# A change to a kernel

A Trainium2 kernel in raw Bass. Each change is traced through the code before it is run; then its result is given, and at the end why.

## The inputs

From the reference program:

~~~python
kernel_name = 'mk_flamingo_gated_d1_seqx_r4_05d586'
~~~

The reference program's inputs, by name, type and shape:

~~~text
x: float32 [16, 128, 256]
ctx_1024: float32 [16, 128, 256]
fside_BxS2_0: float32 [16, 128]
itok_BxS2_0_7: int32 [16, 128]
mask_BxS2_bf0: bool [16, 128]
g_xattn: float32 [1]
g_ffn: float32 [1]
L0_xattn_Wq: float32 [256, 256]
L0_xattn_Wk_b: float32 [8, 256, 256]
L0_xattn_Wv_b: float32 [8, 256, 256]
L0_xattn_Wo: float32 [256, 256]
L0_xattn_bo: float32 [256]
L0_ffn_w_router: float32 [256]
L0_ffn_W_qkv: float32 [768, 256]
L0_ffn_W_out: float32 [256, 256]
L0_ffn_g1: float32 [256]
L0_ffn_g2: float32 [256]
L0_ffn_W1: float32 [682, 256]
L0_ffn_W2: float32 [682, 256]
L0_ffn_W3: float32 [256, 682]
~~~

## The kernel

This version passes the check below. Parts that the changes do not touch are left out, as marked.

~~~python
import numpy as np
import concourse.bass as bass
from concourse import mybir
from contextlib import ExitStack
F32 = mybir.dt.float32
BF16 = mybir.dt.bfloat16
I32 = mybir.dt.int32
U32 = mybir.dt.uint32
U8 = mybir.dt.uint8
ALU = mybir.AluOpType
ACT = mybir.ActivationFunctionType
AX = mybir.AxisListType
P = 128
B = 16
D = 256
KC = D // P
H = 16
HD = D // H
G = 4
C = H // G
SLOT = P // G
E = 8
NTILE = B + E
DFF = 682
FC = 6
DFFP = FC * P
NEG = -float(2 ** 100)
SCALE = 1.0 / float(HD) ** 0.5
LN_EPS = 1e-5
RMS_EPS = 1e-6
# ... lines 31 to 36 stand in the diff
    with stack:
        def sb(name, shape, dt=F32):
            return stack.enter_context(nc.sbuf_tensor(name, shape, dt))
        def pair(name, shape, dt=F32):
            return [sb(f"{name}{s}", shape, dt) for s in range(NS)]
        def sem(name):
            return stack.enter_context(nc.semaphore(name))
        def sems(name, n=NS):
            return [sem(f"{name}{s}") for s in range(n)]
# ... lines 46 to 55 left out
        dve_held = sb("dve_held", [1, 1])
# ... lines 57 to 61 left out
        scan_keep = sb("scan_keep", [P, E, B])
        ones_e = sb("ones_e", [P, E])
# ... lines 64 to 75 stand in the diff
        w3_pad = sb("w3_pad", [P, FC, D])
        g1_col = sb("g1_col", [P, KC])
        g2_col = sb("g2_col", [P, KC])
# ... lines 79 to 100 left out
        expert_f = sb("expert_f", [1, NTILE])
        expert_i = sb("expert_i", [1, NTILE], I32)
        table_zero = sb("table_zero", [NTILE, P])
# ... lines 104 to 118 stand in the diff
        pow_in = pair("pow_in", [P, 2])
        pow_out = pair("pow_out", [P, 2])
        any_open = pair("any_open", [P, 1])
# ... lines 122 to 127 left out
        xn_t = pair("xn_t", [P, KC, P])
        q_t = pair("q_t", [P, C, P])
        k_t = pair("k_t", [P, C, P])
        q_aug = pair("q_aug", [P, C, P])
# ... lines 132 to 139 stand in the diff
        score = pair("score", [P, 1])
        score_wide = pair("score_wide", [P, P])
        h = pair("h", [P, D])
        h_t = pair("h_t", [P, KC, P])
        x2 = pair("x2", [P, D])
        h2 = pair("h2", [P, D])
        h2_t = pair("h2_t", [P, KC, P])
        probs_flat = [t[:, :, :, :].rearrange("p g c m -> p (g c m)") for t in probs]
# ... lines 148 to 153 stand in the diff
        def bank(s, g):
            return banks[4 * s + g]
        bucket_loaded = sem("bucket_loaded")
        small_loaded = sem("small_loaded")
        rows_loaded = sem("rows_loaded")
        weights_loaded = sem("weights_loaded")
        wkv_loaded = sem("wkv_loaded")
        pool_const = sem("pool_const")
        pool_step = sem("pool_step")
        pool_carried = sem("pool_carried")
        consts_ready = sem("consts_ready")
# ... lines 165 to 178 left out
        ctx_gathered = sems("ctx_gathered", UN)
        ctx_turned = sems("ctx_turned", UN)
        ctx_t_ready = sems("ctx_t_ready", UN)
        kv_in_psum = sems("kv_in_psum", UN)
        kv_copied = sems("kv_copied", UN)
        kv_stored = sems("kv_stored", UN)
# ... lines 185 to 188 left out
        v1_ready = sems("v1_ready")
        v2_ready = sems("v2_ready")
        x_bias_ready = sems("x_bias_ready")
        dve_step = sems("dve_step")
# ... lines 193 to 195 left out
        xn_ready = sems("xn_ready")
        xn_in_psum = sems("xn_in_psum")
        xn_t_ready = sems("xn_t_ready")
        q_in_psum = sems("q_in_psum")
        k_in_psum = sems("k_in_psum")
# ... lines 201 to 205 left out
        max_in_psum = sems("max_in_psum")
        q_aug_ready = sems("q_aug_ready")
# ... lines 208 to 216 stand in the diff
        h_ready = sems("h_ready")
        h_in_psum = sems("h_in_psum")
        h_t_ready = sems("h_t_ready")
        h2_ready = sems("h2_ready")
# ... lines 221 to 227 left out
        out_ready = sems("out_ready")
        out_stored = sems("out_stored")
        block = stack.enter_context(nc.Block())
        @block.sync
        def _(sp):
            sp.dma_start(bucket_i[:, :], bucket_t).then_inc(bucket_loaded, 16)
            sp.dma_start(wkv_sb[:, :, :, :].rearrange("p a e n -> p (a e n)"), wkv).then_inc(wkv_loaded, 16)
            sp.wait_ge(table_filled, 16 * B)
            sp.dma_start(table_rows[:, :], token_of_slot.rearrange("(t m) o -> t (m o)", m=P)).then_inc(table_loaded, 16)
            def load_x(s, it):
                sp.dma_start(x_sb[s][:, :], x[bass.ds(NS * it + s, 1), :, :].rearrange("a p d -> (a p) d")
# ... lines 239 to 261 stand in the diff
                sp.wait_ge(kv_stored[j], 16 * (NTILE // UN))
        @block.gpsimd
        def _(pool):
# ... lines 265 to 288 left out
            for g in range(G):
                ins = pool.affine_select(out=minus_one_rows[:, :], in_=minus_one_rows[:, :], compare_op=ALU.not_equal,
# ... lines 291 to 298 left out
            pool.tensor_copy(ident_b[:, :], ident[:, :]).then_inc(consts_ready, 1)
            pool.wait_ge(consts_ready, 1)
            pool.wait_ge(table_zeroed, 16)
            pool.wait_ge(slots_ready, 1)
            for b in range(B):
                pool.indirect_dma_start(out=token_of_slot, out_offset=bass.IndirectOffsetOnAxis(ap=slot_u[:, b:b + 1], axis=0),
# ... lines 305 to 332 stand in the diff
                carry(NTILE + NS * it + s)
                pool.indirect_dma_start(out=kv_raw[s][:, :], out_offset=None, in_=kv_sorted,
                                        in_offset=bass.IndirectOffsetOnAxis(ap=kv_index[s][:, 0:1], axis=0)
                                        ).then_inc(kv_gathered[s], 16)
            def spread_kv(s, it):
                pool.tensor_copy(k_pad[s][:, :, 0:HD], kv_raw[s][:, 0:D].rearrange("p (h d) -> p h d", h=H)
                                 ).then_inc(k_pad_ready[s], 1)
                pool.tensor_copy(v1[s][:, :, 0:HD], kv_raw[s][:, D:2 * D].rearrange("p (h d) -> p h d", h=H)
# ... lines 341 to 377 stand in the diff
            act.dma_start(gates_raw[:, 1:2], g_f.rearrange("(a n) -> a n", a=1).to_broadcast([P, 1])).then_inc(small_loaded, 16)
            act.dma_start(g1_col[:, :], g1).then_inc(small_loaded, 16)
# ... lines 380 to 382 left out
            act.dma_start(router_row[:, :], w_router.rearrange("(a n) -> a n", a=1).to_broadcast([P, D])).then_inc(small_loaded, 16)
            act.dma_start(bias_row[:, :], bo.rearrange("(a n) -> a n", a=1).to_broadcast([P, D])).then_inc(small_loaded, 16)
# ... lines 385 to 405 stand in the diff
                act.wait_ge(xn_in_psum[s], it + 1)
                act.activation(xn_t[s][:, :, :], three(bank(s, 0)[:, 0:D]), ACT.Copy).then_inc(xn_t_ready[s], 1)
            def copy_qk(s, u):
                act.wait_ge(q_in_psum[s], u + 1)
                act.activation(q_t[s][:, :, :], bank(s, 1)[:, :].rearrange("p (c m) -> p c m", c=C),
                               ACT.Copy).then_inc(q_t_ready[s], 1)
                act.wait_ge(k_in_psum[s], u + 1)
                act.activation(k_t[s][:, :, :], bank(s, 2)[:, :].rearrange("p (c m) -> p c m", c=C),
                               ACT.Identity, bias=minus_one_rows[:, 0:1]).then_inc(k_t_ready[s], 1)
            def copy_v(s, it):
                act.wait_ge(v_in_psum[s], it + 1)
                act.activation(v2[s][:, :, 0:HD], bank(s, 3)[:, 0:D].rearrange("p (h d) -> p h d", h=H),
                               ACT.Copy).then_inc(v2_ready[s], 1)
            def exponentials(s, u):
                act.wait_ge(scores_t_ready[s], u + 1)
# ... lines 421 to 429 stand in the diff
            def copy_h2(s, it):
                act.wait_ge(h2_in_psum[s], it + 1)
                act.activation(h2_t[s][:, :, :], three(bank(s, 0)[:, 0:D]), ACT.Copy).then_inc(h2_t_ready[s], 1)
            def tanh_half(s, it):
                act.wait_ge(ff_a_ready[s], it + 1)
# ... lines 435 to 462 stand in the diff
            pe.wait_ge(onehot_ready, 1)
            pe.matmul(banks[6][:, 0:P], before_b[:, :], onehot_b[:, :, :], start=True, stop=True)
            pe.matmul(banks[7][:, 0:P], ones_b[:, :], onehot_b[:, :, :], start=True, stop=True).then_inc(counts_ready, 1)
            pe.wait_ge(table_loaded, 16)
            pe.transpose(banks[5][:, 0:NTILE], table_rows[:, :], ident[0:NTILE, 0:NTILE]).then_inc(table_turned, 1)
            def turn(dst, src):
                for k in range(KC):
                    ins = pe.transpose(dst[:, k * P:(k + 1) * P], src[:, k * P:(k + 1) * P], ident[:, :])
                return ins
            def turn_tile(j, i):
                pe.wait_ge(ctx_gathered[j], 16 * i + 16)
                turn(banks[j % 2], tile_ctx[j]).then_inc(ctx_turned[j], 1)
# ... lines 475 to 481 stand in the diff
                                    start=(k == 0), stop=(k == KC - 1))
                ins.then_inc(kv_in_psum[j], 1)
# ... lines 484 to 490 stand in the diff
                        if j + 1 >= 2:
# ... lines 492 to 497 stand in the diff
            def project_pad(dst, w, act_t):
                for c in range(C):
                    for k in range(KC):
                        ins = pe.matmul(dst[:, c * P:(c + 1) * P], w[:, k, c * P:(c + 1) * P], act_t[:, k, :],
# ... lines 502 to 514 stand in the diff
                return m[:, :].unsqueeze(1).to_broadcast([P, C, P])
            def scores(s, u):
# ... lines 517 to 522 left out
                for c in range(C):
                    for g in range(G):
                        ins = pe.matmul(bank(s, g)[:, c * P:(c + 1) * P], head(q_t[s], c, g), head(k_t[s], c, g),
                                        start=False, stop=(c == C - 1), skip_group_check=True)
                ins.then_inc(scores_ready[s], 1)
            def turn_max(s, u):
                pe.wait_ge(max_ready[s], u + 1)
                for c in range(C):
                    ins = pe.transpose(bank(s, 0)[:, c * P:(c + 1) * P],
                                       max_pad[s][:, c, :, :].rearrange("p g w -> p (g w)"), ident[:, :])
                ins.then_inc(max_in_psum[s], 1)
            def scores_turned(s, u):
# ... lines 535 to 539 left out
                for c in range(C):
                    for g in range(G):
# ... lines 542 to 563 stand in the diff
                pe.transpose(bank(s, 0)[:, 0:P], score_wide[s][:, :], ident[:, :]).then_inc(score_in_psum[s], 1)
            def turn_h(s, it):
                pe.wait_ge(h_ready[s], it + 1)
                turn(bank(s, 3), h[s]).then_inc(h_in_psum[s], 1)
            def qkv_layer2(s, it):
                pe.wait_ge(h_t_ready[s], it + 1)
                project_pad(bank(s, 1), wq2_pad, h_t[s]).then_inc(q_in_psum[s], 1)
                project_pad(bank(s, 2), wk2_pad, h_t[s]).then_inc(k_in_psum[s], 1)
                for k in range(KC):
                    ins = pe.matmul(bank(s, 3)[:, 0:D], h_t[s][:, k, :], wv2[:, k, :], start=(k == 0), stop=(k == KC - 1))
                ins.then_inc(v_in_psum[s], 1)
            def turn_h2(s, it):
                pe.wait_ge(h2_ready[s], it + 1)
                turn(bank(s, 0), h2[s]).then_inc(h2_in_psum[s], 1)
            def ff_place(s, n, first, second):
                return (bank(s, first)[:, n * P:(n + 1) * P] if n < 4 else bank(s, second)[:, (n - 4) * P:(n - 3) * P])
            def ff_up(s, it):
                pe.wait_ge(h2_t_ready[s], it + 1)
                for w, first, second, done in ((w1_pad, 1, 2, ff_a_ready), (w2_pad, 3, 0, ff_b_ready)):
                    for n in range(FC):
                        for k in range(KC):
                            ins = pe.matmul(ff_place(s, n, first, second), w[:, k, n * P:(n + 1) * P], h2_t[s][:, k, :],
                                            start=(k == 0), stop=(k == KC - 1))
                    ins.then_inc(done[s], 1)
            def ff_down(s, it):
                pe.wait_ge(hidden_ready[s], it + 1)
                for n in range(FC):
# ... lines 591 to 636 stand in the diff
                ins = dve.tensor_scalar(onehot[:, e, :], bucket_i[:, :], float(e), None, ALU.is_equal)
            ins.then_inc(route, 1)
            dve.wait_ge(route, 1)
            dve.tensor_copy(onehot_b[:, :, :], onehot[:, :, :]).then_inc(onehot_ready, 1)
            dve.wait_ge(consts_ready, 1)
            dve.wait_ge(counts_ready, 1)
            flat = "p e b -> p (e b)"
            dve.tensor_tensor_scan(totals_scan[:, :, :].rearrange(flat), scan_keep[:, :, :].rearrange(flat),
                                   banks[7][:, 0:P], 0.0, ALU.mult, ALU.add).then_inc(route, 1)
# ... lines 646 to 668 left out
            dve.tensor_reduce(slot_f[:, :], rank[:, :, :].rearrange("p e b -> p b e"), AX.X, ALU.add).then_inc(route, 1)
            dve.wait_ge(route, 13)
            dve.tensor_copy(slot_u[:, :], slot_f[:, :]).then_inc(slots_ready, 1)
            for t in (wq_pad, wq2_pad, wk2_pad):
                dve.memset(t[:, :, :], 0.0)
            for t in (w1_pad, w2_pad):
# ... lines 675 to 681 stand in the diff
            def heads(t):
                return t.rearrange("p (h d) -> p h d", h=H)
            for k in range(KC):
# ... lines 685 to 692 left out
            dve.tensor_scalar(open_cols[:, :], pad_cols[:, :], -NEG, NEG, ALU.mult, ALU.add)
            dve.wait_ge(gates_ready, 1)
            dve.tensor_scalar(bias_row[:, :], bias_row[:, :], gates[:, 0:1], None, ALU.mult).then_inc(weights_ready, 1)
# ... lines 696 to 716 stand in the diff
                dve.memset(dve_held[:, :], 0.0)
                step(s, dve.bn_aggr(mean_var[s][:, :], stats[s][:, :]))
# ... lines 719 to 721 left out
                dve.scalar_tensor_tensor(pow_in[s][:, 1:2], pow_in[s][:, 0:1], RMS_EPS, mean_var[s][:, 1:2],
                                         ALU.mult, ALU.add).then_inc(pow_asked[s], 1)
# ... lines 724 to 741 left out
            def maxima(s, u):
                dve.wait_ge(scores_ready[s], u + 1)
                for g in range(G):
                    ins = dve.tensor_reduce(max_pad[s][:, :, g, HD], bank(s, g)[:, :].rearrange("p (c m) -> p c m", c=C),
                                            AX.X, ALU.max)
                ins.then_inc(max_ready[s], 1)
            def join_max(s, u):
                dve.wait_ge(max_in_psum[s], u + 1)
                dve.tensor_tensor(q_aug[s][:, :, :], bank(s, 0)[:, :].rearrange("p (c m) -> p c m", c=C), q_t[s][:, :, :],
# ... lines 751 to 767 stand in the diff
                                          ALU.subtract, ALU.mult))
                dve.tensor_scalar(h[s][:, :], x1[s][:, :], mean_var[s][:, 0:1], pow_out[s][:, 1:2],
                                  ALU.subtract, ALU.mult).then_inc(h_ready[s], 1)
# ... lines 771 to 774 left out
                dve.tensor_copy(score_wide[s][:, :], score[s][:, 0:1].to_broadcast([P, P])).then_inc(score_ready[s], 1)
            def rank_masks(s, it):
# ... lines 777 to 787 left out
            def residual2(s, it):
                dve.wait_ge(mixed_ready[s], 2 * it + 2)
                step(s, dve.tensor_tensor(x2[s][:, :], bank(s, 2)[:, 0:D], y[s][:, :], ALU.add))
                last_step(s)
                step(s, dve.tensor_tensor_reduce(junk[s][:, :], x2[s][:, :], x2[s][:, :], 1.0 / D, 0.0, ALU.mult,
                                                 ALU.add, score[s][:, 0:1]))
                last_step(s)
                dve.tensor_scalar(pow_in[s][:, :], score[s][:, 0:1].to_broadcast([P, 2]), RMS_EPS, None, ALU.add
                                  ).then_inc(pow_asked[s], 1)
            def normalise_x2(s, it):
                dve.wait_ge(pow_ready[s], 3 * it + 3)
                dve.tensor_scalar(h2[s][:, :], x2[s][:, :], pow_out[s][:, 0:1], None, ALU.mult).then_inc(h2_ready[s], 1)
            def swiglu(s, it):
                dve.wait_ge(tanh_ready[s], it + 1)
                dve.scalar_tensor_tensor(silu_a[s][:, 0:512], tanh_a[s][:, 0:512], 1.0, bank(s, 1)[:, :], ALU.add, ALU.mult)
                step(s, dve.scalar_tensor_tensor(silu_a[s][:, 512:DFFP], tanh_a[s][:, 512:DFFP], 1.0,
                                                 bank(s, 2)[:, 0:DFFP - 512], ALU.add, ALU.mult))
                dve.wait_ge(ff_b_ready[s], it + 1)
                last_step(s)
                dve.scalar_tensor_tensor(hidden[s][:, 0:512], bank(s, 3)[:, :], 0.5, silu_a[s][:, 0:512], ALU.mult, ALU.mult)
                dve.scalar_tensor_tensor(hidden[s][:, 512:DFFP], bank(s, 0)[:, 0:DFFP - 512], 0.5, silu_a[s][:, 512:DFFP],
                                         ALU.mult, ALU.mult).then_inc(hidden_ready[s], 1)
# ... lines 810 to 856 stand in the diff
           L0_xattn_Wv_b, L0_xattn_Wo, L0_xattn_bo, L0_ffn_w_router, L0_ffn_W_qkv, L0_ffn_W_out, L0_ffn_g1,
           L0_ffn_g2, L0_ffn_W1, L0_ffn_W2, L0_ffn_W3):
# ... lines 859 to 883 left out
~~~

## The check

Each version is built for the chip and then run in the instruction-level simulator with its race detector on. The run must end, and the outputs must be finite and agree with the reference within bounds. A version can fail by a data race, a semaphore race, a deadlock, NaN or inf, wrong values, a read of memory that it has not written, or a refusal by the build. The simulator fills memory that was never written with NaN and refuses most reads of bytes that still belong to an earlier tile.

## Change 1, to the kernel above

~~~diff
--- before.py
+++ after.py
@@ -31,6 +31,13 @@
 NS = 2
 NB = B // NS
 UN = 4
+def at_least(eng, sem, n):
+    if not (isinstance(n, int) and n == 0):
+        eng.wait_ge(sem, n)
+def turns(eng, n, body):
+    body(0)
+    with eng.Fori(1, n) as i:
+        body(i)
 def build(nc, x, ctx_in, times, times_t, bucket_t, pad, pad_t, g_x, g_f, wq, wkv, wo, bo,
           w_router, wqkv_t, wout_t, g1, g2, w1t, w2t, w3t, out):
     stack = ExitStack()
@@ -64,12 +71,12 @@
         wkv_sb = sb("wkv_sb", [P, KC, E, 2 * D])
         raw_q = sb("raw_q", [P, KC, D])
         wq_pad = sb("wq_pad", [P, KC, H * SLOT])
-        wo_sb = sb("wo_sb", [P, KC, D])
+        wo_pad = sb("wo_pad", [P, C, D])
         raw_qkv = sb("raw_qkv", [P, KC, 3 * D])
         wq2_pad = sb("wq2_pad", [P, KC, H * SLOT])
         wk2_pad = sb("wk2_pad", [P, KC, H * SLOT])
         wv2 = sb("wv2", [P, KC, D])
-        wout_sb = sb("wout_sb", [P, KC, D])
+        wout_pad = sb("wout_pad", [P, C, D])
         raw_ff = sb("raw_ff", [P, 2, KC, DFF])
         w1_pad = sb("w1_pad", [P, KC, DFFP])
         w2_pad = sb("w2_pad", [P, KC, DFFP])
@@ -104,15 +111,12 @@
         table_rows = sb("table_rows", [NTILE, P])
         table_cols = sb("table_cols", [P, NTILE], U32)
         tile_index = sb("tile_index", [P, UN], U32)
-        tile_ctx = [sb(f"tile_ctx{j}", [P, D]) for j in range(UN)]
-        tile_ctx_t = [sb(f"tile_ctx_t{j}", [P, KC, P]) for j in range(2)]
-        tile_kv = [sb(f"tile_kv{j}", [P, 2 * D]) for j in range(UN)]
         x_sb = pair("x_sb", [P, D])
         kv_index = pair("kv_index", [P, 1], U32)
         kv_raw = pair("kv_raw", [P, 2 * D])
         k_pad = pair("k_pad", [P, H, SLOT])
-        v1 = pair("v1", [P, H, HD + 1])
-        v2 = pair("v2", [P, H, HD + 1])
+        v1 = pair("v1", [P, H, SLOT])
+        v2 = pair("v2", [P, H, SLOT])
         x_bias = pair("x_bias", [P, D])
         stats = pair("stats", [P, 6])
         mean_var = pair("mean_var", [P, 2])
@@ -132,8 +136,9 @@
         max_pad = pair("max_pad", [P, C, G, SLOT])
         probs = pair("probs", [P, G, C, P])
         denom = pair("denom", [P, H])
-        attn = pair("attn", [P, D])
-        attn_t = pair("attn_t", [P, KC, P])
+        mixed_blocks = pair("mixed_blocks", [P, H, SLOT])
+        attn_blocks = pair("attn_blocks", [P, H, SLOT])
+        attn_t = pair("attn_t", [P, C, P])
         x1 = pair("x1", [P, D])
         y = pair("y", [P, D])
         junk = pair("junk", [P, D])
@@ -148,6 +153,10 @@
         tanh_a = [t[:, 0:DFFP] for t in probs_flat]
         silu_a = tanh_a
         hidden = [t[:, DFFP:2 * DFFP] for t in probs_flat]
+        tile_kv = [probs_flat[0][:, j * 2 * D:(j + 1) * 2 * D] for j in range(UN)]
+        tile_ctx = [probs_flat[1][:, j * D:(j + 1) * D] for j in range(UN)]
+        tile_ctx_t = [probs_flat[1][:, (UN + j) * D:(UN + j + 1) * D].rearrange("p (k m) -> p k m", k=KC)
+                      for j in range(2)]
         x3 = pair("x3", [P, D])
         y_out = pair("y_out", [P, D])
         banks = [stack.enter_context(nc.psum_tensor(f"bank{i}", [P, 512], F32)) for i in range(8)]
@@ -208,9 +217,8 @@
         scores_t_ready = sems("scores_t_ready")
         probs_ready = sems("probs_ready")
         pv_ready = sems("pv_ready")
-        attn_ready = sems("attn_ready")
-        attn_in_psum = sems("attn_in_psum")
         attn_t_ready = sems("attn_t_ready")
+        x1_ready = sems("x1_ready")
         mixed_ready = sems("mixed_ready")
         score_ready = sems("score_ready")
         score_in_psum = sems("score_in_psum")
@@ -239,23 +247,28 @@
                              ).then_inc(x_loaded[s], 16)
             for s in range(NS):
                 load_x(s, 0)
-            with sp.Fori(0, NTILE // UN) as i:
+            def store_tiles(i):
                 for j in range(UN):
                     sp.wait_ge(kv_copied[j], i + 1)
                     sp.dma_start(kv_sorted[bass.ds((UN * i + j) * P, P), :], tile_kv[j][:, :]).then_inc(kv_stored[j], 16)
-            def next_loads_and_store(it, more):
+            turns(sp, NTILE // UN, store_tiles)
+            def half(it, s, has_x, has_z, more):
+                if has_z:
+                    sp.wait_ge(out_ready[s], it)
+                    sp.dma_start(out[bass.ds(NS * (it - 1) + s, 1), :, :].rearrange("a p d -> (a p) d"), y_out[s][:, :]
+                                 ).then_inc(out_stored[s], 16)
+                if has_x and more:
+                    sp.wait_ge(x_bias_ready[s], it + 1)
+                    sp.wait_ge(xn_ready[s], it + 1)
+                    load_x(s, it + 1)
+            def rows(it, first=False, last=False, more=True):
                 for s in range(NS):
-                    if more:
-                        sp.wait_ge(x_bias_ready[s], it + 1)
-                        sp.wait_ge(xn_ready[s], it + 1)
-                        load_x(s, it + 1)
-                for s in range(NS):
-                    sp.wait_ge(out_ready[s], it + 1)
-                    sp.dma_start(out[bass.ds(NS * it + s, 1), :, :].rearrange("a p d -> (a p) d"), y_out[s][:, :]
-                                 ).then_inc(out_stored[s], 16)
-            with sp.Fori(0, NB - 1) as it:
-                next_loads_and_store(it, True)
-            next_loads_and_store(NB - 1, False)
+                    half(it, s, not last, not first, more)
+            rows(0, first=True)
+            with sp.Fori(1, NB - 1) as it:
+                rows(it)
+            rows(NB - 1, more=False)
+            rows(NB, last=True)
             for s in range(NS):
                 sp.wait_ge(out_stored[s], 16 * NB)
             for j in range(UN):
@@ -305,28 +318,34 @@
                                         in_=token_ids[:, b:b + 1], in_offset=None).then_inc(table_filled, 16)
             for s in range(NS):
                 pool.memset(k_pad[s][:, :, :], 0.0)
-                pool.memset(v1[s][:, :, :], 1.0)
-                pool.memset(v2[s][:, :, :], 1.0)
+                pool.memset(v1[s][:, :, :], 0.0)
+                pool.memset(v2[s][:, :, :], 0.0)
+                pool.memset(attn_blocks[s][:, :, :], 0.0)
                 pool.memset(max_pad[s][:, :, :, :], 0.0).then_inc(consts_ready, 1)
             pool.wait_ge(consts_ready, 1 + NS)
+            for s in range(NS):
+                pool.memset(v1[s][:, :, HD:HD + 1], 1.0)
+                pool.memset(v2[s][:, :, HD:HD + 1], 1.0).then_inc(consts_ready, 1)
+            pool.wait_ge(consts_ready, 1 + 2 * NS)
             pool.wait_ge(table_ready, 1)
             def hold():
                 pool.wait_ge(table_ready, 1)
             def carry(n):
-                pool.wait_ge(pool_carried, n)
+                at_least(pool, pool_carried, n)
                 pool.tensor_tensor(pool_held[:, :], neg_half[0:1, 0:1], neg_half[0:1, 0:1], ALU.add).then_inc(pool_carried, 1)
-            with pool.Fori(0, NTILE // UN) as i:
+            def gather_tiles(i):
                 hold()
                 for j in range(UN):
-                    pool.wait_ge(ctx_gathered[j], 16 * i)
+                    at_least(pool, ctx_gathered[j], 16 * i)
                 pool.tensor_copy(tile_index[:, :], table_cols[:, bass.ds(UN * i, UN)]).then_inc(index_ready, 1)
                 for j in range(UN):
                     pool.wait_ge(index_ready, i + 1)
-                    pool.wait_ge(ctx_turned[j], i)
+                    at_least(pool, ctx_turned[j], i)
                     carry(UN * i + j)
                     pool.indirect_dma_start(out=tile_ctx[j][:, :], out_offset=None, in_=ctx_in,
                                             in_offset=bass.IndirectOffsetOnAxis(ap=tile_index[:, j:j + 1], axis=0)
                                             ).then_inc(ctx_gathered[j], 16)
+            turns(pool, NTILE // UN, gather_tiles)
             def gather_kv(s, it):
                 pool.tensor_copy(kv_index[s][:, :], slot_u[:, bass.ds(NS * it + s, 1)]).then_inc(kv_index_ready[s], 1)
                 pool.wait_ge(kv_index_ready[s], it + 1)
@@ -341,37 +360,44 @@
                                  ).then_inc(v1_ready[s], 1)
             def add_bias(s, it):
                 pool.wait_ge(x_loaded[s], 16 * it + 16)
-                pool.wait_ge(mixed_ready[s], 2 * it)
+                at_least(pool, x1_ready[s], it)
                 pool.tensor_tensor(x_bias[s][:, :], x_sb[s][:, :], bias_row[:, :], ALU.add).then_inc(x_bias_ready[s], 1)
             def power(s, it, k):
+                if k == 0:
+                    at_least(pool, h2_ready[s], it)
                 pool.wait_ge(pow_asked[s], 3 * it + k + 1)
                 if k == 0:
                     pool.wait_ge(kv_gathered[s], 16 * it + 16)
-                    pool.wait_ge(k_in_psum[s], 2 * it)
-                    pool.wait_ge(pv_ready[s], 2 * it)
+                    at_least(pool, k_in_psum[s], 2 * it)
+                    at_least(pool, pv_ready[s], 2 * it)
                 pool.tensor_tensor(pow_out[s][:, :], pow_in[s][:, :], neg_half[:, :], ALU.pow).then_inc(pow_ready[s], 1)
             for j in range(UN):
                 pool.wait_ge(kv_stored[j], 16 * (NTILE // UN))
             for s in range(NS):
                 gather_kv(s, 0)
             pool.wait_ge(weights_ready, 1)
-            def rows(it, more):
-                for s in range(NS):
+            def half(it, s, has_x, y_it, more):
+                if has_x:
                     power(s, it, 0)
                     spread_kv(s, it)
                     add_bias(s, it)
-                for s in range(NS):
                     if more:
                         hold()
                         pool.wait_ge(v1_ready[s], it + 1)
                         gather_kv(s, it + 1)
-                for s in range(NS):
+                if y_it is not None:
+                    power(1 - s, y_it, 2)
+                if has_x:
                     power(s, it, 1)
-                for s in range(NS):
-                    power(s, it, 2)
-            with pool.Fori(0, NB - 1) as it:
-                rows(it, True)
-            rows(NB - 1, False)
+            def rows(it, first=False, last=False, more=True):
+                half(it, 0, not last, None if first else it - 1, more)
+                if not last:
+                    half(it, 1, True, it, more)
+            rows(0, first=True)
+            with pool.Fori(1, NB - 1) as it:
+                rows(it)
+            rows(NB - 1, more=False)
+            rows(NB, last=True)
         @block.scalar
         def _(act):
             act.dma_start(gates_raw[:, 0:1], g_x.rearrange("(a n) -> a n", a=1).to_broadcast([P, 1])).then_inc(small_loaded, 16)
@@ -385,21 +411,24 @@
             act.dma_start(time_rows[:, :], times.rearrange("(a b) t -> a (b t)", a=1).to_broadcast([P, B * P])).then_inc(rows_loaded, 16)
             act.dma_start(pad_rows[:, :], pad.rearrange("(a b) t -> a (b t)", a=1).to_broadcast([P, B * P])).then_inc(rows_loaded, 16)
             act.dma_start(raw_q[:, :, :], wq.rearrange("(k p) n -> p k n", p=P)).then_inc(weights_loaded, 16)
-            act.dma_start(wo_sb[:, :, :], wo.rearrange("(k p) n -> p k n", p=P)).then_inc(weights_loaded, 16)
             act.dma_start(raw_qkv[:, :, :], wqkv_t.rearrange("(k p) n -> p k n", p=P)).then_inc(weights_loaded, 16)
-            act.dma_start(wout_sb[:, :, :], wout_t.rearrange("(k p) n -> p k n", p=P)).then_inc(weights_loaded, 16)
             act.dma_start(raw_ff[:, 0, :, :], w1t.rearrange("(k p) n -> p k n", p=P)).then_inc(weights_loaded, 16)
             act.dma_start(raw_ff[:, 1, :, :], w2t.rearrange("(k p) n -> p k n", p=P)).then_inc(weights_loaded, 16)
             act.dma_start(w3_pad[:, 0:FC - 1, :], w3t[0:(FC - 1) * P, :].rearrange("(k p) n -> p k n", p=P)).then_inc(weights_loaded, 16)
             act.wait_ge(dve_const, 1)
+            for g in range(G):
+                for dst, src in ((wo_pad, wo), (wout_pad, wout_t)):
+                    act.dma_start(dst[SLOT * g:SLOT * g + HD, :, :],
+                                  src.rearrange("(c g j) n -> g j c n", c=C, g=G)[g]).then_inc(weights_loaded, 16)
             act.dma_start(w3_pad[0:DFF - (FC - 1) * P, FC - 1, :], w3t[(FC - 1) * P:DFF, :]).then_inc(weights_loaded, 16)
             act.wait_ge(small_loaded, 16 * 8)
             act.activation(gates[:, :], gates_raw[:, :], ACT.Tanh).then_inc(gates_ready, 1)
-            with act.Fori(0, NTILE // UN) as i:
+            def copy_tiles(i):
                 for j in range(UN):
                     act.wait_ge(ctx_turned[j], i + 1)
                     act.activation(tile_ctx_t[j % 2][:, :, :], banks[j % 2][:, 0:D].rearrange("p (k m) -> p k m", k=KC),
                                    ACT.Copy).then_inc(ctx_t_ready[j], 1)
+            turns(act, NTILE // UN, copy_tiles)
             def three(t):
                 return t.rearrange("p (k m) -> p k m", k=KC)
             def copy_xn(s, it):
@@ -421,9 +450,6 @@
                 for g in range(G):
                     act.activation(probs[s][:, g, :, :], bank(s, g)[:, :].rearrange("p (c m) -> p c m", c=C),
                                    ACT.Exp, scale=SCALE).then_inc(probs_ready[s], 1)
-            def copy_attn(s, u):
-                act.wait_ge(attn_in_psum[s], u + 1)
-                act.activation(attn_t[s][:, :, :], three(bank(s, 1)[:, 0:D]), ACT.Copy).then_inc(attn_t_ready[s], 1)
             def copy_h(s, it):
                 act.wait_ge(h_in_psum[s], it + 1)
                 act.activation(h_t[s][:, :, :], three(bank(s, 3)[:, 0:D]), ACT.Copy).then_inc(h_t_ready[s], 1)
@@ -435,28 +461,30 @@
                 act.activation(tanh_a[s][:, 0:512], bank(s, 1)[:, :], ACT.Tanh, scale=0.5)
                 act.activation(tanh_a[s][:, 512:DFFP], bank(s, 2)[:, 0:DFFP - 512], ACT.Tanh, scale=0.5
                                ).then_inc(tanh_ready[s], 1)
-            with act.Fori(0, NB) as it:
-                for s in range(NS):
+            def half(it, s, has_x, y_it):
+                t = 1 - s
+                if y_it is not None:
+                    copy_h(t, y_it)
+                    copy_qk(t, 2 * y_it + 1)
+                    copy_v(t, y_it)
+                if has_x:
                     copy_xn(s, it)
-                for s in range(NS):
                     copy_qk(s, 2 * it)
-                for s in range(NS):
+                if y_it is not None:
+                    exponentials(t, 2 * y_it + 1)
+                if has_x:
                     exponentials(s, 2 * it)
-                for s in range(NS):
-                    copy_attn(s, 2 * it)
-                for s in range(NS):
-                    copy_h(s, it)
-                for s in range(NS):
-                    copy_qk(s, 2 * it + 1)
-                    copy_v(s, it)
-                for s in range(NS):
-                    exponentials(s, 2 * it + 1)
-                for s in range(NS):
-                    copy_attn(s, 2 * it + 1)
-                for s in range(NS):
-                    copy_h2(s, it)
-                for s in range(NS):
-                    tanh_half(s, it)
+                if y_it is not None:
+                    copy_h2(t, y_it)
+                    tanh_half(t, y_it)
+            def rows(it, first=False, last=False):
+                half(it, 0, not last, None if first else it - 1)
+                if not last:
+                    half(it, 1, True, it)
+            rows(0, first=True)
+            with act.Fori(1, NB) as it:
+                rows(it)
+            rows(NB, last=True)
         @block.tensor
         def _(pe):
             pe.wait_ge(consts_ready, 1)
@@ -475,7 +503,7 @@
             def project_tile(j, i):
                 expert = nc.tensor.value_load(expert_i[0:1, bass.ds(UN * i + j, 1)], min_val=0, max_val=E - 1)
                 pe.wait_ge(ctx_t_ready[j], i + 1)
-                pe.wait_ge(kv_copied[j], i)
+                at_least(pe, kv_copied[j], i)
                 for k in range(KC):
                     ins = pe.matmul(banks[2 + j][:, :], tile_ctx_t[j % 2][:, k, :],
                                     wkv_sb[:, k, bass.ds(expert, 1), :].rearrange("p a n -> p (a n)"),
@@ -484,7 +512,7 @@
             pe.wait_ge(wkv_loaded, 16)
             pe.wait_ge(experts_ready, 1)
             pe.wait_ge(table_ready, 1)
-            with pe.Fori(0, NTILE // UN) as i:
+            def tiles(i):
                 turn_tile(0, i)
                 for j in range(UN):
                     if j + 1 < UN:
@@ -492,6 +520,7 @@
                             pe.wait_ge(ctx_t_ready[j - 1], i + 1)
                         turn_tile(j + 1, i)
                     project_tile(j, i)
+            turns(pe, NTILE // UN, tiles)
             def turn_xn(s, it):
                 pe.wait_ge(xn_ready[s], it + 1)
                 turn(bank(s, 0), xn[s]).then_inc(xn_in_psum[s], 1)
@@ -502,13 +531,13 @@
                                         start=(k == 0), stop=(k == KC - 1))
                 return ins
             def q_and_k_layer1(s, it):
-                pe.wait_ge(xn_t_ready[s], it + 1)
-                project_pad(bank(s, 1), wq_pad, xn_t[s]).then_inc(q_in_psum[s], 1)
                 pe.wait_ge(k_pad_ready[s], it + 1)
                 for c in range(C):
                     ins = pe.transpose(bank(s, 2)[:, c * P:(c + 1) * P],
                                        k_pad[s][:, G * c:G * c + G, :].rearrange("p g w -> p (g w)"), ident[:, :])
                 ins.then_inc(k_in_psum[s], 1)
+                pe.wait_ge(xn_t_ready[s], it + 1)
+                project_pad(bank(s, 1), wq_pad, xn_t[s]).then_inc(q_in_psum[s], 1)
             def head(t, c, g):
                 return t[SLOT * g:SLOT * g + SLOT, c, :]
             def four(m):
@@ -542,22 +571,17 @@
                         ins = pe.matmul(bank(s, g)[:, c * P:(c + 1) * P], head(k_t[s], c, g), head(q_aug[s], c, g),
                                         start=False, stop=(c == C - 1), skip_group_check=True)
                 ins.then_inc(scores_t_ready[s], 1)
-            def weigh_values(s, u, v, v_sem, n):
-                pe.wait_ge(v_sem[s], n)
+            def weigh_values(s, u, v):
                 for g in range(G):
                     pe.wait_ge(probs_ready[s], G * u + g + 1)
                     for c in range(C):
-                        hh = G * c + g
-                        ins = pe.matmul(bank(s, 0)[:, hh * (HD + 1):(hh + 1) * (HD + 1)], probs[s][:, g, c, :],
-                                        v[s][:, hh, :], start=True, stop=True)
+                        ins = pe.matmul(bank(s, 0)[SLOT * g:SLOT * g + SLOT, c * P:(c + 1) * P], v[s][:, G * c + g, :],
+                                        probs[s][:, g, c, :], start=True, stop=True)
                 ins.then_inc(pv_ready[s], 1)
-            def turn_attn(s, u):
-                pe.wait_ge(attn_ready[s], u + 1)
-                turn(bank(s, 1), attn[s]).then_inc(attn_in_psum[s], 1)
             def mix_heads(s, u, w):
                 pe.wait_ge(attn_t_ready[s], u + 1)
-                for k in range(KC):
-                    ins = pe.matmul(bank(s, 2)[:, 0:D], attn_t[s][:, k, :], w[:, k, :], start=(k == 0), stop=(k == KC - 1))
+                for c in range(C):
+                    ins = pe.matmul(bank(s, 2)[:, 0:D], attn_t[s][:, c, :], w[:, c, :], start=(c == 0), stop=(c == C - 1))
                 ins.then_inc(mixed_ready[s], 1)
             def turn_score(s, it):
                 pe.wait_ge(score_ready[s], it + 1)
@@ -591,46 +615,56 @@
                     ins = pe.matmul(bank(s, 1)[:, 0:D], hidden[s][:, n * P:(n + 1) * P], w3_pad[:, n, :],
                                     start=(n == 0), stop=(n == FC - 1))
                 ins.then_inc(ff_ready[s], 1)
-            def attention(it, layer):
-                u = 2 * it + layer
-                for s in range(NS):
-                    if layer == 1:
-                        pe.wait_ge(v2_ready[s], it + 1)
-                    scores(s, u)
-                for s in range(NS):
-                    turn_max(s, u)
-                    scores_turned(s, u)
-                for s in range(NS):
-                    if layer == 0:
-                        weigh_values(s, u, v1, v1_ready, it + 1)
-                    else:
-                        weigh_values(s, u, v2, v2_ready, it + 1)
-                for s in range(NS):
-                    turn_attn(s, u)
-                for s in range(NS):
-                    mix_heads(s, u, wo_sb if layer == 0 else wout_sb)
             pe.wait_ge(weights_ready, 1)
-            pe.wait_ge(consts_ready, 1 + NS)
-            with pe.Fori(0, NB) as it:
-                for s in range(NS):
+            pe.wait_ge(consts_ready, 1 + 2 * NS)
+            def half(it, s, has_x, y_it, has_z):
+                t = 1 - s
+                has_y = y_it is not None
+                if has_y:
+                    turn_h(t, y_it)
+                    turn_score(t, y_it)
+                    qkv_layer2(t, y_it)
+                if has_z:
+                    ff_down(s, it - 1)
+                if has_x:
                     turn_xn(s, it)
-                for s in range(NS):
                     q_and_k_layer1(s, it)
-                attention(it, 0)
-                for s in range(NS):
-                    turn_score(s, it)
-                    turn_h(s, it)
-                for s in range(NS):
-                    qkv_layer2(s, it)
-                attention(it, 1)
-                for s in range(NS):
-                    turn_h2(s, it)
-                for s in range(NS):
-                    ff_up(s, it)
-                for s in range(NS):
-                    ff_down(s, it)
+                if has_y:
+                    pe.wait_ge(v2_ready[t], y_it + 1)
+                    scores(t, 2 * y_it + 1)
+                if has_x:
+                    scores(s, 2 * it)
+                if has_y:
+                    turn_max(t, 2 * y_it + 1)
+                    scores_turned(t, 2 * y_it + 1)
+                if has_x:
+                    turn_max(s, 2 * it)
+                    scores_turned(s, 2 * it)
+                if has_y:
+                    weigh_values(t, 2 * y_it + 1, v2)
+                if has_x:
+                    pe.wait_ge(v1_ready[s], it + 1)
+                    weigh_values(s, 2 * it, v1)
+                if has_y:
+                    mix_heads(t, 2 * y_it + 1, wout_pad)
+                if has_x:
+                    mix_heads(s, 2 * it, wo_pad)
+                if has_y:
+                    turn_h2(t, y_it)
+                    ff_up(t, y_it)
+            def rows(it, first=False, last=False):
+                half(it, 0, not last, None if first else it - 1, not first)
+                if not last:
+                    half(it, 1, True, it, not first)
+            rows(0, first=True)
+            with pe.Fori(1, NB) as it:
+                rows(it)
+            rows(NB, last=True)
+            ff_down(1, NB - 1)
         @block.vector
         def _(dve):
+            dve.memset(wo_pad[:, :, :], 0.0)
+            dve.memset(wout_pad[:, :, :], 0.0)
             dve.memset(w3_pad[:, FC - 1, :], 0.0).then_inc(dve_const, 1)
             dve.wait_ge(bucket_loaded, 16)
             for e in range(E):
@@ -675,7 +709,7 @@
                 ins = dve.memset(t[:, :, DFF:DFFP], 0.0)
             ins.then_inc(dve_const, 1)
             dve.wait_ge(dve_const, 2)
-            dve.wait_ge(weights_loaded, 16 * 8)
+            dve.wait_ge(weights_loaded, 16 * (6 + 2 * G))
             dve.wait_ge(small_loaded, 16 * 8)
             def padded(t, k):
                 return t[:, k, :].rearrange("p (h w) -> p h w", h=H)[:, :, 0:HD]
@@ -696,21 +730,20 @@
             dve.wait_ge(weights_ready, 1)
             dve.wait_ge(table_turned, 1)
             dve.tensor_copy(table_cols[:, :], banks[5][:, 0:NTILE]).then_inc(table_ready, 1)
-            with dve.Fori(0, NTILE // UN) as i:
+            def copy_tiles(i):
                 for j in range(UN):
                     dve.wait_ge(kv_in_psum[j], i + 1)
-                    dve.wait_ge(kv_stored[j], 16 * i)
+                    at_least(dve, kv_stored[j], 16 * i)
                     dve.tensor_copy(tile_kv[j][:, :], banks[2 + j][:, :]).then_inc(kv_copied[j], 1)
-            STEPS = 21
-            class Chain:
-                def __init__(self, s, it):
-                    self.s, self.base, self.n = s, STEPS * it, 0
-            chains = {}
+            turns(dve, NTILE // UN, copy_tiles)
+            X_STEPS, Y_STEPS, Z_STEPS = 15, 8, 2
+            ROW_STEPS = X_STEPS + Y_STEPS + Z_STEPS
+            base, count = [0] * NS, [0] * NS
             def step(s, ins):
-                chains[s].n += 1
+                count[s] += 1
                 ins.then_inc(dve_step[s], 1)
             def last_step(s):
-                dve.wait_ge(dve_step[s], chains[s].base + chains[s].n)
+                dve.wait_ge(dve_step[s], base[s] + count[s])
             def moments(s, src):
                 step(s, dve.bn_stats(stats[s][:, :], src))
                 last_step(s)
@@ -751,17 +784,22 @@
                                   ALU.add).then_inc(q_aug_ready[s], 1)
             def divide(s, u):
                 dve.wait_ge(pv_ready[s], u + 1)
-                o = bank(s, 0)[:, 0:H * (HD + 1)].rearrange("p (h d) -> p h d", h=H)
-                step(s, dve.reciprocal(denom[s][:, :].unsqueeze(2), o[:, :, HD:HD + 1]))
-                last_step(s)
-                dve.tensor_tensor(attn[s][:, :].rearrange("p (h d) -> p h d", h=H), o[:, :, 0:HD],
-                                  denom[s][:, :].unsqueeze(2).to_broadcast([P, H, HD]), ALU.mult).then_inc(attn_ready[s], 1)
+                step(s, dve.transpose(mixed_blocks[s][:, :, :].rearrange("p h w -> p (h w)"), bank(s, 0)[:, :]))
+                last_step(s)
+                step(s, dve.reciprocal(denom[s][:, :].unsqueeze(2), mixed_blocks[s][:, :, HD:HD + 1]))
+                last_step(s)
+                step(s, dve.tensor_tensor(attn_blocks[s][:, :, 0:HD], mixed_blocks[s][:, :, 0:HD],
+                                          denom[s][:, :].unsqueeze(2).to_broadcast([P, H, HD]), ALU.mult))
+                last_step(s)
+                dve.transpose(attn_t[s][:, :, :].rearrange("p c m -> p (c m)"),
+                              attn_blocks[s][:, :, :].rearrange("p h w -> p (h w)")).then_inc(attn_t_ready[s], 1)
             def residual1(s, it):
                 dve.wait_ge(mixed_ready[s], 2 * it + 1)
                 dve.wait_ge(x_bias_ready[s], it + 1)
                 step(s, dve.scalar_tensor_tensor(x1[s][:, :], bank(s, 2)[:, 0:D], gates[:, 0:1], x_bias[s][:, :],
                                                  ALU.mult, ALU.add))
                 last_step(s)
+                dve.memset(dve_held[:, :], 0.0).then_inc(x1_ready[s], 1)
             def normalise_x1(s, it):
                 dve.wait_ge(pow_ready[s], 3 * it + 2)
                 step(s, dve.tensor_scalar(y[s][:, :], x1[s][:, :], mean_var[s][:, 0:1], pow_out[s][:, 0:1],
@@ -810,47 +848,58 @@
             def residual3(s, it):
                 dve.wait_ge(ff_ready[s], it + 1)
                 step(s, dve.tensor_tensor(x3[s][:, :], bank(s, 1)[:, 0:D], x2[s][:, :], ALU.add))
-                dve.wait_ge(out_stored[s], 16 * it)
+                at_least(dve, out_stored[s], 16 * it)
                 last_step(s)
                 dve.scalar_tensor_tensor(y_out[s][:, :], x3[s][:, :], gates[:, 1:2], x1[s][:, :], ALU.mult, ALU.add
                                          ).then_inc(out_ready[s], 1)
-            with dve.Fori(0, NB) as it:
-                for s in range(NS):
-                    chains[s] = Chain(s, it)
+            dve.wait_ge(consts_ready, 1 + 2 * NS)
+            def half(it, s, has_x, y_it, has_z):
+                t = 1 - s
+                has_y = y_it is not None
+                if has_z:
+                    swiglu(s, it - 1)
+                if has_x:
                     dve.wait_ge(x_loaded[s], 16 * it + 16)
                     moments(s, x_sb[s][:, :])
                     time_masks(s, it)
-                for s in range(NS):
+                if has_y:
+                    rank_masks(t, y_it)
+                if has_x:
                     normalise_x(s, it)
-                for s in range(NS):
+                if has_z:
+                    residual3(s, it - 1)
+                if has_y:
+                    maxima(t, 2 * y_it + 1)
+                    join_max(t, 2 * y_it + 1)
+                if has_x:
                     maxima(s, 2 * it)
-                for s in range(NS):
                     join_max(s, 2 * it)
-                for s in range(NS):
+                if has_y:
+                    divide(t, 2 * y_it + 1)
+                if has_x:
                     divide(s, 2 * it)
-                for s in range(NS):
+                if has_y:
+                    residual2(t, y_it)
+                    normalise_x2(t, y_it)
+                if has_x:
                     residual1(s, it)
                     moments(s, x1[s][:, :])
-                for s in range(NS):
                     normalise_x1(s, it)
-                for s in range(NS):
-                    rank_masks(s, it)
-                for s in range(NS):
-                    maxima(s, 2 * it + 1)
-                for s in range(NS):
-                    join_max(s, 2 * it + 1)
-                for s in range(NS):
-                    divide(s, 2 * it + 1)
-                for s in range(NS):
-                    residual2(s, it)
-                for s in range(NS):
-                    normalise_x2(s, it)
-                for s in range(NS):
-                    swiglu(s, it)
-                for s in range(NS):
-                    residual3(s, it)
-                for s in range(NS):
-                    assert chains[s].n == STEPS, chains[s].n
+            def rows(it, first=False, last=False):
+                count[:] = [0, 0]
+                if not first:
+                    base[0], base[1] = ROW_STEPS * it - Z_STEPS, ROW_STEPS * it - Y_STEPS - Z_STEPS
+                half(it, 0, not last, None if first else it - 1, not first)
+                if not last:
+                    half(it, 1, True, it, not first)
+                    assert count[0] == ROW_STEPS - Z_STEPS * first, count
+                    assert count[1] == (X_STEPS if first else ROW_STEPS), count
+            rows(0, first=True)
+            with dve.Fori(1, NB) as it:
+                rows(it)
+            rows(NB, last=True)
+            swiglu(1, NB - 1)
+            residual3(1, NB - 1)
 _ORDER = ["x", "ctx", "times", "times_t", "bucket_t", "pad", "pad_t", "g_x", "g_f", "wq", "wkv", "wo", "bo",
           "w_router", "wqkv_t", "wout_t", "g1", "g2", "w1t", "w2t", "w3t"]
 def kernel(x, ctx_1024, fside_BxS2_0, itok_BxS2_0_7, mask_BxS2_bf0, g_xattn, g_ffn, L0_xattn_Wq, L0_xattn_Wk_b,
~~~

### Trace

1. Diff, in order.
- Helpers `at_least` (skips a literal zero wait) and `turns` (peels trip 0).
- `wo_pad`, `wout_pad` [P,4,256] replace `wo_sb`, `wout_sb`.
- `tile_ctx`, `tile_ctx_t`, `tile_kv` become views of `probs_flat`; `v1`, `v2` widen to SLOT=32.
- `mixed_blocks`, `attn_blocks` replace `attn`; `attn_t` becomes [P,4,P].
- Semaphores: `attn_ready`, `attn_in_psum` go, `x1_ready` comes.
- SP, Pool, ACT, PE and DVE loops become half-row pipelines: X of stream s beside Y of stream 1-s, with Z (`ff_down`, `residual3`) of row it-1 inside the next X.
- Pool: zero and ones memsets, `consts_ready` up to 5.
- ACT: padded weight loads, `copy_attn` removed.
- PE: k transposes before q in `q_and_k_layer1`; `weigh_values` writes slots on partitions; `turn_attn` removed.
- DVE: `divide` by two transposes, `x1_ready`, new step counts.

2. Do the new views fit? `probs` is G*C*P = 4*4*128 = 2048 floats per partition. `tile_kv[3]` ends at 4*512 = 2048. `tile_ctx` ends at 1024, `tile_ctx_t` at (4+2)*256 = 1536. They fit. Can an exponential overwrite a tile still being stored? Pool runs `pool.wait_ge(kv_stored[j], 16 * (NTILE // UN))` before `gather_kv`, whose data feeds k_pad, the scores and then the exponentials. The chain orders the reuse.

3. Space: additions are 4096 (weights), 3840 (v1, v2), 8192-2048 (blocks less attn) and 2048 (attn_t) = 16128 bytes. Removals are 4096+2048+8192 = 14336. Growth is 1792 bytes; the total cannot be formed from the printed lines.

4. Weight counts: raw_q, raw_qkv, two raw_ff, w3 main and w3 tail are 6, the padded loads are 2*4 = 8. DVE waits 16*(6+2G) = 16*14, which matches. The padded rows are zeroed before `dve_const` reaches 1, which ACT waits for. Rearranging wo as (c g j) with c=g=4 gives j=16, matching `dst[SLOT*g:SLOT*g+HD]`.

5. Constants: `consts_ready` is 1, then 3 after the two max_pad memsets, then 5 after the ones memsets. Pool waits 3 before writing ones over zeroed v1 and v2. PE and DVE both wait 5, which covers `attn_blocks` and `max_pad`. `spread_kv` writes only 0:HD, so the ones column survives.

6. The new attention layout: `weigh_values` writes bank(s,0) partitions 32g..32g+31, columns cP..cP+127, from v [128,32] and probs [128,128]. The output starts at 0/32/64/96, legal column tiles. No two of these matmuls accumulate, so a `first_mm` clear harms nothing. Bank g=0 scores are consumed by `probs_ready` 4u+1 before quadrant 0 is overwritten. The block transpose gives partition 32g+i, block b, slot d; slot 16 is the denominator for that same head and query. The second transpose restores 32g+d with columns (c m), matching `wo_pad`. The Trainium skill describes the Vector engine's transpose as independent 32×32 blocks, which is what this layout needs. Values agree.

7. Pool: `add_bias` now waits `x1_ready` it. `residual1` increments it after `last_step`, so x_bias was read. `power(s,it,0)` waits `h2_ready` it, so pow_out was read by `normalise_x2`. Order 0, then (t,2), then (s,1) matches DVE's moments, residual2, residual1. No cycle appears.

8. SP in half it=1, s=0 waits `out_ready` 1 and stores row 0. `residual3(s,1)` then needs `out_stored` 16. The counts fit.

9. Banks in half(1, 0): PE issues `ff_down(0, 0)` into `bank(s, 1)[:, 0:D]`, after `hidden_ready`. Swiglu and tanh reads of banks 1, 2, 3 and 0 are finished by then. `turn_xn` writes bank 0, and the k transposes write bank 2; both are free.

10. Is bank 1 free when q is written? The writer is `project_pad(bank(s, 1), wq_pad, xn_t[s])`, covering columns 0:512. Its waits are `k_pad_ready` 2 and `xn_t_ready` 2. The last reader of the earlier contents is `residual3(0, 0)`: `dve.tensor_tensor(x3[s][:, :], bank(s, 1)[:, 0:D], x2[s][:, :], ALU.add)`.
DVE order in this half is swiglu(0,0), moments, time_masks, rank_masks(1,0), `normalise_x(s, it)`, and only then `residual3(s, it - 1)`. The xn that PE turns comes from `normalise_x`, whose body is left out.

11. Could something carry residual3's read to PE? `xn_t_ready` comes from ACT `copy_xn`, which waits `xn_in_psum`, from PE `turn_xn`, which waits `xn_ready`. That xn is produced in a DVE call before residual3. `k_pad_ready` comes from Pool after pow_asked, kv_gathered, k_in_psum, pv_ready and h2_ready of earlier work; none follows residual3. The residual's own increments, `dve_step` and `out_ready`, are waited on only by DVE and SP; no printed PE wait names them. `ff_ready` orders PE before DVE, the wrong direction here. Swapping k ahead of q adds delay but no order.

12. In the earlier version residual3 ended the trip and normalise_x of the next trip followed it on the in-order Vector queue, so `xn_ready` covered the read. The new placement loses that. Thus a PE write and a DVE read share bank 1 in all quadrants with no order. The skill's PSUM rule says two engines on one bank and quadrant at once collide, and calls for a semaphore guard per bank.

13. Remaining: `scores(s, 2*it)` writes all banks of s after q_t and k_t, later than this; `exponentials` overwrite hidden only after ff_down on the same in-order PE. Bank 2 of t at `qkv_layer2` follows h_ready, hence residual1. Step counts X 15, Y 8, Z 2 agree with the changed divide and bases: base[0] at it=1 is 25-2 = 23 = 15+8.

14. Forecast: building, layout, counts and progress look sound. The fault is q's write to bank(s,1) against residual3's read, first met in half(1,0) and repeated for both streams. It is independent of the schedule for a detector of ordering, so a data race is expected first. The left-out normalise_x body is the only uncertainty.

Verdict before the run: it fails with a data race (chance of passing: 8 in 100).

### Result

The version failed with a data race.

~~~text
PsumBankConflict: PSUM bank conflict (core 0): PE WRITE(bank1) and the earlier DVE READ(bank1) both use PSUM bank 1, partitions 0-31, and nothing orders them: the earlier instruction is DVE instruction #174 and engine PE is only synchronized with DVE instructions through #173.
Prior Instruction I-2305 : DVE TensorTensor wait:S[ff_ready0]>=R[DVE_DVE___fori_2218_i_snap_2221] out=[dt.float32@x30_set:[[256, 128], [1, 256]]] in=[dt.float32@bank1_set:[[512, 128], [1, 256]], dt.float32@x20_set:[[256, 128], [1, 256]]] op=AluOpType.add  update:S[dve_step0]++1
Current Instruction I-1380 :  PE Matmult wait:S[xn_t_ready0]>=R[PE_tmp_1369] out=[dt.float32@bank1_set:[[512, 128], [1, 128]]] in=[dt.float32@xn_t0_set:[[256, 128], [1, 128]], dt.float32@wq_pad_set:[[1024, 128], [1, 128]]] start_tensor_calc=True stop_tensor_calc=False tile_size=(128, 128) tile_position=(0, 0) 
~~~

## Trying a fix

Steps 10 to 12 found this. I-1380 is the first q matmul, released by `xn_t_ready0`; I-2305 is `residual3`'s bank 1 read, DVE instruction #174, while PE is synchronized only through #173. PE must wait for `out_ready[s]` at `it`; `residual3` can stay where it is.

~~~diff
--- before.py
+++ after.py
@@ -538,4 +538,5 @@
                 ins.then_inc(k_in_psum[s], 1)
                 pe.wait_ge(xn_t_ready[s], it + 1)
+                at_least(pe, out_ready[s], it)
                 project_pad(bank(s, 1), wq_pad, xn_t[s]).then_inc(q_in_psum[s], 1)
             def head(t, c, g):
~~~

`out_ready[s]` reaches `it` when `residual3(s, it - 1)` ends, after its bank 1 read on the same queue; row 0 skips the wait. No cycle shows: `ff_down` precedes the wait on PE, and `normalise_x` needs nothing that follows it. SP's store of the row before needs only earlier work. No space or step count changes. The risk is a later fault, hidden so far, in the rest of the loop or the last row. Chance of passing: 83 in 100.

The patched version passed the check.

The run confirms that waiting for `out_ready[s]` before q closes the conflict in both streams, and the check found no second fault; the patched version was not run on a chip. It cures the fault. `out_ready` comes after the write of `y_out`, somewhat later than the bank 1 read, so q loses its overlap with that tail too. "PE must wait for `out_ready[s]`" is too strong: `residual3` ahead of `normalise_x` would let `xn_ready` cover the read, as it did before the change. That order was not run, and the body of `normalise_x` is left out.

## Why change 1 failed

The deciding rule is on the Trainium skill's PSUM page: a TensorE write and a VectorE access to one bank and quadrant must be ordered by semaphore, since the hardware does not arbitrate. Before the change, `residual3` ended the trip ahead of the next `normalise_x`, so the existing `xn_ready` wait was enough. On a chip, overlap would raise `PSUM_COLLISION`, and the colliding read would mostly return wrong data. Whether the timing overlaps there is not run, but nothing prevents it in the failing version.

The trace in hindsight. Step 10 decided it, by setting `normalise_x(s, it)` before `residual3(s, it - 1)` on DVE against the q write to bank 1; steps 11 and 12 closed off other orderings and named what had protected the read. Step 13 passes `scores(s, 2*it)` too easily: in the failing version it is later than q in PE order, but `q_t` and `k_t` do not follow `residual3`, so no printed wait orders that write to bank 1 after the read either. In the patched version the wait before q covers `scores` as well, through PE order. The byte sums (16128 less 14336 is 1792), the 14 weight loads, and base 23 = 15 + 8 recount correctly. The individual step totals rest partly on left-out bodies. The failing run settles the doubt left in step 14: nothing in the unprinted `normalise_x` body orders the read before the write. That run shows stream 0 only; the code for stream 1 is the same, and the patch sits in the function that both streams call.

To carry over. When a change moves a PSUM access on its engine's queue, check that the next access by another engine to the same bank and quadrant still waits, directly or through a chain, for a semaphore raised by the moved access or by a later engine instruction or drain of that queue. Check in the same way that the moved access still waits for the accesses that must come before it.
